# A change to a kernel

A Trainium2 kernel in raw Bass. Each change is traced through the code before it is run; then its result is given, and at the end why.

## The inputs

From the reference program:

~~~python
kernel_name = 'mk_sandwich_d1_jaxref_r8_bac0d4'
_drawn_inputs = setup_inputs
def setup_inputs(seed: int=0):
    np.random.seed(seed)
    _w = jnp.asarray
    def _L0_attn_setup():
        import jax, jax.numpy as jnp
        import numpy as np
        import math
        B, L, D, H = (2, 256, 128, 16)
        def _log_sparse_mask(L):
            m = np.zeros((L, L), dtype=bool)
            for i in range(L):
                for k in range(int(math.log2(i + 1)) + 1):
                    j = i - 2 ** k
                    if j >= 0:
                        m[i, j] = True
                m[i, i] = True
            return m
        key = jax.random.key(seed)
        ks = jax.random.split(key, 9)
        s = 0.02
        return {'x': jax.random.normal(ks[0], (B, L, D), dtype=jnp.float32), 'Wq': jax.random.normal(ks[1], (D, D), dtype=jnp.float32) * s, 'bq': jnp.zeros((D,), dtype=jnp.float32), 'Wk': jax.random.normal(ks[2], (D, D), dtype=jnp.float32) * s, 'bk': jnp.zeros((D,), dtype=jnp.float32), 'Wv': jax.random.normal(ks[3], (D, D), dtype=jnp.float32) * s, 'bv': jnp.zeros((D,), dtype=jnp.float32), 'Wo': jax.random.normal(ks[4], (D, D), dtype=jnp.float32) * s, 'bo': jnp.zeros((D,), dtype=jnp.float32)}
    _L0_attn_in = _L0_attn_setup()
    def _L0_ffn_setup():
        import jax, jax.numpy as jnp
        import numpy as np
        import math
        BETA = 0.9
        THRESHOLD = 1.0
        NUM_STEPS = 5
        ALPHA = 2.0
        @jax.custom_vjp
        def spike_fn(u):
            return (u > 0).astype(u.dtype)
        def _spike_fwd(u):
            return (spike_fn(u), u)
        def _spike_bwd(u, g):
            s = jnp.pi / 2.0 * ALPHA * u
            return (g * (ALPHA / 2.0) / (1.0 + s * s),)
        spike_fn.defvjp(_spike_fwd, _spike_bwd)
        key = jax.random.key(seed)
        k1, k2, k3 = jax.random.split(key, 3)
        n_embd = 128
        x = jax.random.normal(k1, (4, 256, n_embd), dtype=jnp.float32)
        W_fc = jax.random.normal(k2, (4 * n_embd, n_embd), dtype=jnp.float32) / math.sqrt(n_embd)
        W_proj = jax.random.normal(k3, (n_embd, 4 * n_embd), dtype=jnp.float32) / math.sqrt(4 * n_embd)
        return {'x': x, 'W_fc': W_fc, 'W_proj': W_proj}
    _L0_ffn_in = _L0_ffn_setup()
    _d = {'L0_attn_x': _L0_attn_in['x'], 'L0_attn_Wq': _L0_attn_in['Wq'], 'L0_attn_bq': _L0_attn_in['bq'], 'L0_attn_Wk': _L0_attn_in['Wk'], 'L0_attn_bk': _L0_attn_in['bk'], 'L0_attn_Wv': _L0_attn_in['Wv'], 'L0_attn_bv': _L0_attn_in['bv'], 'L0_attn_Wo': _L0_attn_in['Wo'], 'L0_attn_bo': _L0_attn_in['bo'], 'L0_ffn_W_fc': _L0_ffn_in['W_fc'], 'L0_ffn_W_proj': _L0_ffn_in['W_proj']}
    _x0 = _d['L0_attn_x']
    _d['L0_attn_x'] = jax.random.normal(jax.random.fold_in(jax.random.key(seed), 1), (4, 1024, 128), dtype=_x0.dtype)
    del _x0
    return _d
def setup_inputs(seed=0):
    import zlib
    import numpy as np
    out = dict(_drawn_inputs(seed))
    spreads = {'L0_attn_bq': (0.0, 0.8),
     'L0_attn_bk': (0.0, 0.8),
     'L0_attn_bv': (0.0, 0.1),
     'L0_attn_bo': (0.0, 0.1)}
    factors = {'L0_attn_Wq': 8.0, 'L0_attn_Wk': 8.0}
    for name, (base, spread) in spreads.items():
        noise = np.random.default_rng([zlib.crc32(name.encode()), seed]).standard_normal(out[name].shape)
        drawn = base * np.exp(spread * noise) if base else spread * noise
        out[name] = jnp.asarray(drawn.astype(out[name].dtype))
    for name, factor in factors.items():
        out[name] = (out[name] * factor).astype(out[name].dtype)
    return out
~~~

## The kernel

This version passes the check below.

~~~python
from contextlib import ExitStack
import numpy as np
import concourse.bass as bass
from concourse import mybir
F32 = mybir.dt.float32
F32R = mybir.dt.float32r
ALU = mybir.AluOpType
ACT = mybir.ActivationFunctionType
AX = mybir.AxisListType
BETA, THRESHOLD, STEPS = 0.9, 1.0, 5
EPS = 1e-5
P = 128
PE_ORDER = [
    ("values", 0, 0), ("attention", -1, 1), ("scores", 0, 0), ("scores", 0, 1), ("scores", 0, 2),
    ("turn ff", -1, 0), ("up", -1, 0), ("down", -1, 0), ("turn in", 1, 0), ("turn in", 1, 1),
    ("queries", 1, 0), ("keys", 1, 0), ("turn ff", -1, 1), ("up", -1, 1), ("down", -1, 1),
    ("spread", 0, 0), ("spread", 0, 1), ("attention", 0, 0)]
ACT_ORDER = [
    ("values", 0, 0), ("attention", -1, 1), ("norm mid", -1, 0), ("norm ff", -1, 0),
    ("norm mid", -1, 1), ("turned ff", -1, 0), ("hidden", -1, 0), ("exp", 0, 0),
    ("outputs", -1, 0), ("norm in", 1, 0), ("norm in", 1, 1), ("turned in", 1, 0),
    ("turned in", 1, 1), ("norm ff", -1, 1), ("queries, keys", 1, 0), ("turned ff", -1, 1),
    ("high parts", 0, 0), ("hidden", -1, 1), ("outputs", -1, 1), ("norm out", -1, 0),
    ("norm out", -1, 1), ("attention", 0, 0)]
DVE_ORDER = [
    ("products", 0, 0), ("moments mid", -1, 0), ("products", 0, 1), ("moments ff", -1, 0),
    ("products", 0, 2), ("moments mid", -1, 1), ("moments in", 1, 0), ("moments in", 1, 1),
    ("max and shift", 0, 0), ("moments ff", -1, 1), ("sum of v", 0, 0), ("inverse", 0, 0),
    ("spikes", -1, 0), ("moments out", -1, 0), ("weights * v", 0, 0), ("spikes", -1, 1),
    ("moments out", -1, 1), ("weights * v", 0, 1)]
POOL_ORDER = [
    ("rsqrt mid", -1, 0), ("residual", -1, 0), ("rsqrt ff", -1, 0), ("rsqrt mid", -1, 1),
    ("residual", -1, 1), ("rsqrt in", 1, 0), ("rsqrt in", 1, 1), ("differences", 0, 0),
    ("rsqrt ff", -1, 1), ("normalise", 0, 0), ("low parts", 0, 0), ("rsqrt out", -1, 0),
    ("final", -1, 0), ("merge", 0, 0), ("rsqrt out", -1, 1), ("final", -1, 1), ("merge", 0, 1)]
BANKS = {"values": 2, "queries": 2, "keys": 2, "turn in": 1, "turn ff": 1, "attention": 1,
         "up": 4, "down": 1}
X_ORDER = [(stage, lag, part, BANKS[stage]) for stage, lag, part in PE_ORDER if stage in BANKS]
def spikes_of(y):
    y = np.float32(y)
    mem, spikes = np.float32(0), 0
    for _ in range(STEPS):
        reset = np.float32(mem - np.float32(THRESHOLD) > 0)
        mem = np.float32(np.float32(np.float32(BETA) * mem) + y) - reset * np.float32(THRESHOLD)
        spikes += int(mem - np.float32(THRESHOLD) > 0)
    return spikes
def spike_thresholds():
    found = []
    for n in range(STEPS):
        low, high = np.float32(0), np.float32(2 * THRESHOLD)
        while np.nextafter(low, high) < high:
            middle = np.float32((low + high) / 2)
            if middle in (low, high):
                middle = np.nextafter(low, high)
            low, high = (middle, high) if spikes_of(middle) <= n else (low, middle)
        found.append(float(low))
    return found
def log_sparse_block(nc, x, wq_t, bq, wk_t, bk, wv_t, bv, wo_t, bo, wfc_t, wproj_t, out):
    B, L, D = x.shape
    H = 16
    HD = D // H
    FF = wfc_t.shape[1]
    FB = FF // P
    TB = L // P
    HALF = L // 2
    OFFSETS = [0] + [1 << k for k in range(L.bit_length() - 1)]
    NK = len(OFFSETS)
    SLOTS = NK + 1
    BASE = NK
    PAD = OFFSETS[-1]
    SCALE = 1.0 / float(np.sqrt(HD))
    GROUPS = [range(g, min(g + 4, NK)) for g in range(0, NK, 4)]
    PAIRS = [(k, k + 1) for k in range(0, NK - 1, 2)]
    THRESHOLDS = spike_thresholds()
    SPREADS = []
    for h in range(2):
        t0, t1 = h * TB // 2, (h + 1) * TB // 2
        SPREADS.append([(pair, t, 2) for pair in PAIRS for t in range(t0, t1, 2)]
                       + [((NK - 1,), t, 2) for t in range(t0, t1, 2) if t * P >= PAD]
                       + [((BASE,), t0, TB // 2)])
    NW = 3
    NX = 2
    S0, NS = len(SPREADS[0]), len(SPREADS[0]) + len(SPREADS[1])
    assert D == P and L == 1024 and NS % NW == 0 and SLOTS * P == 3 * 512
    x_rows = x.rearrange("b (i p) d -> b p i d", p=P)
    out_rows = out.rearrange("b (i p) d -> b p i d", p=P)
    ctx = ExitStack()
    with ctx:
        def sb(name, shape, dt=F32):
            return ctx.enter_context(nc.sbuf_tensor(name, shape, dt))
        def pb(name, shape, dt=F32):
            return ctx.enter_context(nc.psum_tensor(name, shape, dt))
        def sem(name):
            return ctx.enter_context(nc.semaphore(name))
        wq_sb, wk_sb, wv_sb, wo_sb = (sb(n, [P, D]) for n in ("wq_sb", "wk_sb", "wv_sb", "wo_sb"))
        wfc_sb = sb("wfc_sb", [P, FF])
        wproj_sb = sb("wproj_sb", [P, FB, D])
        bias_cols = sb("bias_cols", [P, 3])
        bo_row = sb("bo_row", [P, D])
        bo_hi, bo_lo = sb("bo_hi", [P, D], F32R), sb("bo_lo", [P, D], F32R)
        first_row = sb("first_row", [P, P])
        first_row_r = sb("first_row_r", [P, P], F32R)
        ident = sb("ident", [P, P])
        head_sum = sb("head_sum", [P, 2, 32])
        spread = sb("spread", [P, TB, P])
        spread_r = sb("spread_r", [P, TB, P], F32R)
        neg_half = sb("neg_half", [P, TB])
        x_all = sb("x_all", [P, B, TB, D])
        xn_in, xn_ff = sb("xn_in", [P, TB, D]), sb("xn_ff", [P, TB, D])
        xnT_in, xnT_ff = sb("xnT_in", [P, L]), sb("xnT_ff", [P, L])
        qT, kT = sb("qT", [P, L]), sb("kT", [P, L])
        vT = sb("vT", [P, PAD + L])
        v_parts = sb("v_parts", [P, 2])
        v_total = sb("v_total", [P, 1])
        qk = sb("qk", [P, NK, L])
        wv = sb("wv", [P, NK, L])
        s_max, s_sum, z_inv = sb("s_max", [P, P]), sb("s_sum", [P, P]), sb("z_inv", [P, P])
        es = sb("es", [P, SLOTS, P])
        wt = sb("wt", [P, SLOTS, P])
        wt_hi, wt_lo = sb("wt_hi", [P, SLOTS, P], F32R), sb("wt_lo", [P, SLOTS, P], F32R)
        attn = sb("attn", [P, TB, D])
        hid = sb("hid", [P, FB, L])
        y_sb = sb("y_sb", [P, TB, D])
        spikes = sb("spikes", [P, TB, D])
        LN = ("in", "mid", "ff", "out")
        sums = {n: sb(f"sums_{n}", [P, TB, 6]) for n in LN}
        mom = {n: sb(f"mom_{n}", [P, TB, 2]) for n in LN}
        neg_mean = {n: sb(f"neg_mean_{n}", [P, TB]) for n in LN}
        var_eps = {n: sb(f"var_eps_{n}", [P, TB]) for n in LN}
        rstd = {n: sb(f"rstd_{n}", [P, TB]) for n in LN}
        shift = {n: sb(f"shift_{n}", [P, TB]) for n in LN}
        scores = pb("scores", [P, SLOTS, P])
        wbank = [pb(f"wbank{i}", [P, 512]) for i in range(NW)]
        xbank = [pb(f"xbank{i}", [P, 512]) for i in range(NX)]
        NG = len(GROUPS)
        MERGES = [(0, 2, 2), (4, 6, 4), (0, 4, 4), (0, 8, 5)]
        NM = len(MERGES)
        NLOADS = 9
        def first(b):
            return isinstance(b, int) and b == 0
        def fill(stage, b, h=0):
            at = [(name, half) for name, _, half, _ in X_ORDER].index((stage, h))
            step = b - X_ORDER[at][1]
            def banks(it, upto):
                return sum(n for _, lag, _, n in X_ORDER[:upto] if 0 <= it + lag < B)
            if isinstance(step, int):
                return sum(banks(it, len(X_ORDER)) for it in range(-1, step)) + banks(step, at)
            whole = banks(1, len(X_ORDER))
            return (step - 1) * whole + sum(banks(it, len(X_ORDER)) for it in (-1, 0)) + banks(1, at)
        def fill_bank(stage, b, h=0):
            lag = next(lag for name, lag, half, _ in X_ORDER if (name, half) == (stage, h))
            return fill(stage, b if isinstance(b, int) else 1 + lag, h) % NX
        def run(engine, order, stages):
            for it in range(-1, B + 1):
                for stage, lag, part in order:
                    if 0 <= it + lag < B:
                        stages[stage](it + lag, part)
        def per_slot(row):
            return row.unsqueeze(1).to_broadcast([P, NK, P])
        def rows_of(bank):
            return xbank[bank][:, :].rearrange("p (i d) -> p i d", d=D)
        def half_rows(h):
            return slice(4 * h, 4 * h + 4)
        def two_offsets(tokens, step):
            partitions, run = tokens.ap
            return bass.AP(tensor=tokens.tensor, offset=tokens.offset,
                           ap=[list(partitions), [step, 2], list(run)])
        weights_in, bo_in, x_in, stored = sem("weights_in"), sem("bo_in"), sem("x_in"), sem("stored")
        pool_set, dve_set = sem("pool_set"), sem("dve_set")
        ln_sums = {n: sem(f"ln_sums_{n}") for n in LN}
        ln_mom = {n: sem(f"ln_mom_{n}") for n in LN}
        ln_var = {n: sem(f"ln_var_{n}") for n in LN}
        ln_rstd = {n: sem(f"ln_rstd_{n}") for n in LN}
        ln_shift = {n: sem(f"ln_shift_{n}") for n in LN}
        ln_done = {n: sem(f"ln_done_{n}") for n in LN}
        x_filled, x_emptied = sem("x_filled"), sem("x_emptied")
        hid_ready = sem("hid_ready")
        v_summed = sem("v_summed")
        qk_ready = sem("qk_ready")
        scores_ready = sem("scores_ready")
        max_ready, shifted, exp_ready = sem("max_ready"), sem("shifted"), sem("exp_ready")
        sum_ready, z_ready, inv_ready = sem("sum_ready"), sem("z_ready"), sem("inv_ready")
        diff_ready, wt_ready = sem("diff_ready"), sem("wt_ready")
        hi_ready, lo_ready = sem("hi_ready"), sem("lo_ready")
        spread_ready = sem("spread_ready")
        wv_ready = sem("wv_ready")
        merged = sem("merged")
        x1_ready, out_ready = sem("x1_ready"), sem("out_ready")
        spike_step = sem("spike_step")
        block = ctx.enter_context(nc.Block())
        @block.sync
        def _(sp):
            def load_x(b):
                sp.dma_start(x_all[:, b, :, :], x_rows[b, :, :, :]).then_inc(x_in, 16)
            load_x(0)
            loads = [(wq_sb[:, :], wq_t), (wk_sb[:, :], wk_t), (bias_cols[:, 0:1], bq),
                     (bias_cols[:, 1:2], bk), (bias_cols[:, 2:3], bv), (wv_sb[:, :], wv_t),
                     (wo_sb[:, :], wo_t), (wfc_sb[:, :], wfc_t),
                     (wproj_sb[:, :, :], wproj_t.rearrange("(f p) d -> p f d", p=P))]
            assert len(loads) == NLOADS
            for dst, src in loads:
                sp.dma_start(dst, src).then_inc(weights_in, 16)
            sp.wait_ge(pool_set, 1)
            sp.dma_start(bo_row[0:1, :], bo).then_inc(bo_in, 16)
            for b in range(1, B):
                sp.wait_ge(x_in, 16 * b)
                load_x(b)
            for b in range(B):
                for h in range(2):
                    sp.wait_ge(out_ready, 2 * b + h + 1)
                    sp.dma_start(out_rows[b, :, half_rows(h), :], x_all[:, b, half_rows(h), :])\
                        .then_inc(stored, 16)
            sp.wait_ge(stored, 16 * 2 * B)
        @block.gpsimd
        def _(pool):
            g = nc.gpsimd
            g.memset(bo_row[:, :], 0.0).then_inc(pool_set, 1)
            g.memset(ident[:, :], 0.0)
            g.memset(first_row[:, :], 0.0)
            g.memset(head_sum[:, :, :], 1.0)
            g.memset(spread[:, :, :], 0.0)
            g.memset(neg_half[:, :], -0.5).then_inc(pool_set, 1)
            pool.wait_ge(pool_set, 2)
            g.affine_select(out=ident[:, :], in_=ident[:, :], compare_op=ALU.not_equal, fill=1.0,
                            base=0, pattern=[[-1, P]], channel_multiplier=1)
            g.affine_select(out=first_row[:, :], in_=first_row[:, :], compare_op=ALU.not_equal,
                            fill=1.0, base=0, pattern=[[0, P]], channel_multiplier=1)
            g.affine_select(out=head_sum[:, :, :], in_=head_sum[:, :, :], compare_op=ALU.is_ge,
                            fill=0.0, base=0, pattern=[[HD * H, 2], [-HD, 2 * H]],
                            channel_multiplier=1).then_inc(pool_set, 1)
            pool.wait_ge(pool_set, 3)
            g.affine_select(out=head_sum[:, :, :], in_=head_sum[:, :, :], compare_op=ALU.is_ge,
                            fill=0.0, base=HD - 1, pattern=[[-HD * H, 2], [HD, 2 * H]],
                            channel_multiplier=-1)
            for t in range(TB):
                part = spread[:, t, :].rearrange("p (h d) -> p h d", d=HD)
                last = g.affine_select(out=part, in_=part, compare_op=ALU.not_equal, fill=1.0,
                                       base=-H * t, pattern=[[-1, H], [0, HD]], channel_multiplier=1)
            last.then_inc(pool_set, 1)
            def rsqrt(n, b, h):
                pool.wait_ge(ln_var[n], 2 * b + h + 1)
                if not first(b):
                    pool.wait_ge(ln_done[n], 2 * b + h - 1)
                r = half_rows(h)
                g.tensor_tensor(out=rstd[n][:, r], in0=var_eps[n][:, r], in1=neg_half[:, r],
                                op=ALU.pow).then_inc(ln_rstd[n], 1)
                pool.wait_ge(ln_rstd[n], 2 * b + h + 1)
                g.tensor_tensor(out=shift[n][:, r], in0=neg_mean[n][:, r], in1=rstd[n][:, r],
                                op=ALU.mult).then_inc(ln_shift[n], 1)
            def differences(b, h):
                pool.wait_ge(exp_ready, b + 1)
                if not first(b):
                    pool.wait_ge(lo_ready, b)
                g.tensor_tensor(out=wt[:, 0:NK, :], in0=es[:, 0:NK, :], in1=per_slot(es[:, BASE, :]),
                                op=ALU.subtract).then_inc(diff_ready, 1)
            def normalise(b, h):
                pool.wait_ge(inv_ready, b + 1)
                pool.wait_ge(diff_ready, b + 1)
                g.tensor_tensor(out=wt[:, BASE, :], in0=es[:, BASE, :], in1=z_inv[:, :], op=ALU.mult)
                g.tensor_tensor(out=wt[:, 0:NK, :], in0=wt[:, 0:NK, :], in1=per_slot(z_inv[:, :]),
                                op=ALU.mult).then_inc(wt_ready, 1)
            def low_parts(b, h):
                pool.wait_ge(hi_ready, b + 1)
                if not first(b):
                    pool.wait_ge(spread_ready, NS * b)
                g.tensor_tensor(out=wt_lo[:, :, :], in0=wt[:, :, :], in1=wt_hi[:, :, :].bitcast(F32),
                                op=ALU.subtract).then_inc(lo_ready, 1)
            def merge(b, h):
                tok = slice(h * HALF, (h + 1) * HALF)
                for n, (into, other, pairs) in enumerate(MERGES):
                    pool.wait_ge(wv_ready, NS * b + S0 * h + 2 * pairs)
                    if n >= 2:
                        pool.wait_ge(merged, NM * (2 * b + h) + n)
                    g.tensor_tensor(out=wv[:, into:into + 2, tok], in0=wv[:, into:into + 2, tok],
                                    in1=wv[:, other:other + 2, tok], op=ALU.add).then_inc(merged, 1)
            def residual(b, h):
                pool.wait_ge(ln_done["mid"], 2 * b + h + 1)
                r = half_rows(h)
                g.tensor_tensor(out=x_all[:, b, r, :], in0=x_all[:, b, r, :], in1=attn[:, r, :],
                                op=ALU.add).then_inc(x1_ready, 1)
            def final(b, h):
                pool.wait_ge(ln_done["out"], 2 * b + h + 1)
                r = half_rows(h)
                g.tensor_tensor(out=x_all[:, b, r, :], in0=x_all[:, b, r, :], in1=spikes[:, r, :],
                                op=ALU.add).then_inc(out_ready, 1)
            run(pool, POOL_ORDER, {
                "differences": differences, "normalise": normalise, "low parts": low_parts,
                "merge": merge, "residual": residual, "final": final,
                "rsqrt in": lambda b, h: rsqrt("in", b, h), "rsqrt mid": lambda b, h: rsqrt("mid", b, h),
                "rsqrt ff": lambda b, h: rsqrt("ff", b, h), "rsqrt out": lambda b, h: rsqrt("out", b, h)})
        @block.scalar
        def _(act):
            s = nc.scalar
            def empty(stage, b, h, n, dst, func=ACT.Identity, **more):
                act.wait_ge(x_filled, fill(stage, b, h) + n + 1)
                bank = (fill_bank(stage, b, h) + n) % NX
                src = rows_of(bank) if len(dst.shape) == 3 else xbank[bank][:, :]
                s.activation(dst, src, func, **more).then_inc(x_emptied, 1)
            def norm(n, b, h, src, dst):
                act.wait_ge(ln_shift[n], 2 * b + h + 1)
                for i in range(4 * h, 4 * h + 4):
                    row = s.activation(dst[:, i, :], src[:, i, :], ACT.Identity,
                                       bias=shift[n][:, i:i + 1], scale=rstd[n][:, i:i + 1])
                row.then_inc(ln_done[n], 1)
            def norm_in(b, h):
                if not first(b):
                    act.wait_ge(x_filled, fill("turn in", b - 1, h) + 1)
                norm("in", b, h, x_all[:, b, :, :], xn_in)
            def norm_ff(b, h):
                if not first(b):
                    act.wait_ge(x_filled, fill("turn ff", b - 1, h) + 1)
                norm("ff", b, h, x_all[:, b, :, :], xn_ff)
            def turned_in(b, h):
                if not first(b):
                    act.wait_ge(x_filled, fill("values", b - 1) + 2)
                empty("turn in", b, h, 0, xnT_in[:, h * HALF:(h + 1) * HALF])
            def turned_ff(b, h):
                if not first(b):
                    act.wait_ge(x_filled, fill("up", b - 1, h) + FB)
                empty("turn ff", b, h, 0, xnT_ff[:, h * HALF:(h + 1) * HALF])
            def queries_keys(b, h):
                if not first(b):
                    act.wait_ge(qk_ready, NG * b)
                for c, (stage, dst) in enumerate((("queries", qT), ("keys", kT))):
                    for n in range(2):
                        empty(stage, b, 0, n, dst[:, n * HALF:(n + 1) * HALF],
                              bias=bias_cols[:, c:c + 1])
            def values(b, h):
                if not first(b):
                    act.wait_ge(wv_ready, NS * b)
                for n in range(2):
                    empty("values", b, 0, n, vT[:, PAD + n * HALF:PAD + (n + 1) * HALF],
                          bias=bias_cols[:, 2:3], accum_out=v_parts[:, n:n + 1])
            def exponent(b, h):
                act.wait_ge(shifted, b + 1)
                s.activation(es[:, :, :], es[:, :, :], ACT.Exp, scale=SCALE).then_inc(exp_ready, 1)
            def high_parts(b, h):
                act.wait_ge(wt_ready, b + 1)
                if not first(b):
                    act.wait_ge(spread_ready, NS * b)
                s.activation(wt_hi[:, :, :], wt[:, :, :], ACT.Identity).then_inc(hi_ready, 1)
            def attention_rows(b, h):
                if not first(b):
                    act.wait_ge(x1_ready, 2 * b + h - 1)
                empty("attention", b, h, 0, attn[:, half_rows(h), :])
            def hidden(b, h):
                if not first(b):
                    act.wait_ge(x_filled, fill("down", b - 1, h) + 1)
                part = [hid[:, f, h * HALF:(h + 1) * HALF] for f in range(FB)]
                for f in range(FB + 1):
                    if f < FB:
                        empty("up", b, h, f, part[f], ACT.Relu)
                    if f >= 1:
                        act.wait_ge(x_emptied, fill("up", b, h) + f)
                        s.activation(part[f - 1], part[f - 1], ACT.Square).then_inc(hid_ready, 1)
            def outputs(b, h):
                if not first(b):
                    act.wait_ge(spike_step, STEPS * (2 * b + h - 1))
                empty("down", b, h, 0, y_sb[:, half_rows(h), :])
            act.wait_ge(weights_in, 16 * NLOADS)
            run(act, ACT_ORDER, {
                "values": values, "queries, keys": queries_keys, "turned in": turned_in,
                "turned ff": turned_ff, "norm in": norm_in, "norm ff": norm_ff,
                "norm mid": lambda b, h: norm("mid", b, h, attn, attn),
                "norm out": lambda b, h: norm("out", b, h, spikes, spikes),
                "exp": exponent, "high parts": high_parts, "attention": attention_rows,
                "hidden": hidden, "outputs": outputs})
        @block.vector
        def _(dve):
            v = nc.vector
            def moments(n, b, h, src, eps):
                at, r = 2 * b + h + 1, half_rows(h)
                if not first(b):
                    dve.wait_ge(ln_mom[n], at - 2)
                for i in range(4 * h, 4 * h + 4):
                    last = v.bn_stats(sums[n][:, i, :], src[:, i, :])
                last.then_inc(ln_sums[n], 1)
                dve.wait_ge(ln_sums[n], at)
                if not first(b):
                    dve.wait_ge(ln_var[n], at - 2)
                for i in range(4 * h, 4 * h + 4):
                    last = v.bn_aggr(mom[n][:, i, :], sums[n][:, i, :])
                last.then_inc(ln_mom[n], 1)
                dve.wait_ge(ln_mom[n], at)
                if not first(b):
                    dve.wait_ge(ln_shift[n], at - 2)
                v.tensor_scalar(neg_mean[n][:, r], mom[n][:, r, 0], -1.0, None, ALU.mult)
                v.tensor_scalar(var_eps[n][:, r], mom[n][:, r, 1], eps, None, ALU.add)\
                    .then_inc(ln_var[n], 1)
            def products(b, g):
                if g == 0:
                    dve.wait_ge(x_emptied, fill("keys", b) + 2)
                if not first(b):
                    dve.wait_ge(scores_ready, NG * (b - 1) + g + 1)
                for k in GROUPS[g]:
                    o = OFFSETS[k]
                    last = v.tensor_tensor(out=qk[:, k, o:L], in0=qT[:, o:L], in1=kT[:, 0:L - o],
                                           op=ALU.mult)
                last.then_inc(qk_ready, 1)
            def shift_scores(b, h):
                dve.wait_ge(scores_ready, NG * b + NG)
                v.tensor_reduce(s_max[:, :], scores[:, :, :].rearrange("p k t -> p t k"), AX.X,
                                ALU.max).then_inc(max_ready, 1)
                dve.wait_ge(max_ready, b + 1)
                if not first(b):
                    dve.wait_ge(wt_ready, b)
                v.tensor_tensor(out=es[:, :, :], in0=scores[:, :, :],
                                in1=s_max[:, :].unsqueeze(1).to_broadcast([P, SLOTS, P]),
                                op=ALU.subtract).then_inc(shifted, 1)
            def inverse(b, h):
                dve.wait_ge(exp_ready, b + 1)
                v.tensor_reduce(s_sum[:, :], es[:, 0:NK, :].rearrange("p k t -> p t k"), AX.X,
                                ALU.add).then_inc(sum_ready, 1)
                dve.wait_ge(sum_ready, b + 1)
                v.scalar_tensor_tensor(out=s_sum[:, :], in0=es[:, BASE, :], scalar=float(L - NK),
                                       in1=s_sum[:, :], op0=ALU.mult, op1=ALU.add).then_inc(z_ready, 1)
                dve.wait_ge(z_ready, b + 1)
                if not first(b):
                    dve.wait_ge(wt_ready, b)
                v.reciprocal(z_inv[:, :], s_sum[:, :]).then_inc(inv_ready, 1)
            def value_total(b, h):
                dve.wait_ge(x_emptied, fill("values", b) + 2)
                v.tensor_tensor(out=v_total[:, :], in0=v_parts[:, 0:1], in1=v_parts[:, 1:2],
                                op=ALU.add).then_inc(v_summed, 1)
            def weighted_values(b, h):
                dve.wait_ge(x_emptied, fill("values", b) + 2)
                if not first(b):
                    dve.wait_ge(x_filled, fill("attention", b - 1, h) + 1)
                done = NS * b + S0 * h
                for n, (slots, t0, blocks) in enumerate(SPREADS[h]):
                    dve.wait_ge(spread_ready, done + n + 1)
                    lo, hi = t0 * P, (t0 + blocks) * P
                    k, bank = slots[0], wbank[(S0 * h + n) % NW]
                    if len(slots) == 2:
                        back = vT[:, PAD + lo - OFFSETS[k]:PAD + hi - OFFSETS[k]]
                        both = two_offsets(back, OFFSETS[k] - OFFSETS[k + 1])
                        last = v.tensor_tensor(out=wv[:, k:k + 2, lo:hi],
                                               in0=bank[:, :].rearrange("p (k t) -> p k t", k=2),
                                               in1=both, op=ALU.mult)
                    elif k != BASE:
                        last = v.tensor_tensor(out=wv[:, k, lo:hi], in0=bank[:, 0:hi - lo],
                                               in1=vT[:, PAD + lo - OFFSETS[k]:PAD + hi - OFFSETS[k]],
                                               op=ALU.mult)
                    elif lo < PAD:
                        dve.wait_ge(v_summed, b + 1)
                        last = v.tensor_scalar(wv[:, NK - 1, lo:hi], bank[:, :], v_total[:, 0:1], None,
                                               ALU.mult)
                    else:
                        dve.wait_ge(wv_ready, done + n)
                        last = v.scalar_tensor_tensor(out=wv[:, NK - 1, lo:hi], in0=bank[:, :],
                                                      scalar=v_total[:, 0:1], in1=wv[:, NK - 1, lo:hi],
                                                      op0=ALU.mult, op1=ALU.add)
                    last.then_inc(wv_ready, 1)
            def count_spikes(b, h):
                if not first(b):
                    dve.wait_ge(out_ready, 2 * b + h - 1)
                dve.wait_ge(x_emptied, fill("down", b, h) + 1)
                y, c = y_sb[:, half_rows(h), :], spikes[:, half_rows(h), :]
                for n, threshold in enumerate(THRESHOLDS):
                    if n == 0:
                        last = v.tensor_scalar(c, y, threshold, None, ALU.is_gt)
                    else:
                        dve.wait_ge(spike_step, STEPS * (2 * b + h) + n)
                        last = v.scalar_tensor_tensor(out=c, in0=y, scalar=threshold, in1=c,
                                                      op0=ALU.is_gt, op1=ALU.add)
                    last.then_inc(spike_step, 1)
            def mid_moments(b, h):
                dve.wait_ge(x_emptied, fill("attention", b, h) + 1)
                moments("mid", b, h, attn, EPS)
            def ff_moments(b, h):
                dve.wait_ge(x1_ready, 2 * b + h + 1)
                moments("ff", b, h, x_all[:, b, :, :], EPS)
            def in_moments(b, h):
                dve.wait_ge(x_in, 16 * (b + 1))
                moments("in", b, h, x_all[:, b, :, :], EPS)
            def out_moments(b, h):
                dve.wait_ge(spike_step, STEPS * (2 * b + h + 1))
                moments("out", b, h, spikes, EPS * STEPS ** 2)
            v.memset(vT[:, 0:PAD], 0.0)
            for k in range(1, NK):
                v.memset(qk[:, k, 0:OFFSETS[k]], 0.0)
            v.memset(scores[:, BASE, :], 0.0).then_inc(dve_set, 1)
            dve.wait_ge(pool_set, 4)
            dve.wait_ge(bo_in, 16)
            v.tensor_copy(spread_r[:, :, :], spread[:, :, :])
            v.tensor_copy(first_row_r[:, :], first_row[:, :])
            v.tensor_copy(bo_hi[:, :], bo_row[:, :]).then_inc(dve_set, 1)
            dve.wait_ge(dve_set, 2)
            v.tensor_tensor(out=bo_lo[:, :], in0=bo_row[:, :], in1=bo_hi[:, :].bitcast(F32),
                            op=ALU.subtract).then_inc(dve_set, 1)
            run(dve, DVE_ORDER, {
                "products": products, "max and shift": shift_scores, "sum of v": value_total,
                "inverse": inverse, "weights * v": weighted_values, "spikes": count_spikes,
                "moments in": in_moments, "moments mid": mid_moments, "moments ff": ff_moments,
                "moments out": out_moments})
        @block.tensor
        def _(pe):
            t = nc.tensor
            def bank_for(stage, b, h, n):
                at = fill(stage, b, h) + n - NX + 1
                if not isinstance(at, int) or at >= 1:
                    pe.wait_ge(x_emptied, at)
                return (fill_bank(stage, b, h) + n) % NX
            def turn(stage, norm, b, h, src):
                pe.wait_ge(ln_done[norm], 2 * b + h + 1)
                bank = xbank[bank_for(stage, b, h, 0)]
                for i in range(4):
                    last = t.transpose(bank[:, i * P:(i + 1) * P], src[:, 4 * h + i, :], ident[:, :])
                last.then_inc(x_filled, 1)
            def project(stage, w, b):
                pe.wait_ge(x_emptied, fill("turn in", b, 1) + 1)
                for n in range(2):
                    bank = xbank[bank_for(stage, b, 0, n)]
                    t.matmul(bank[:, :], w[:, :], xnT_in[:, n * HALF:(n + 1) * HALF], start=True,
                             stop=True).then_inc(x_filled, 1)
            def score(b, g):
                pe.wait_ge(qk_ready, NG * b + g + 1)
                if not first(b) and g == 0:
                    pe.wait_ge(shifted, b)
                k0, k1 = GROUPS[g][0], GROUPS[g][-1] + 1
                for half in range(2):
                    for j in range(4):
                        tok = (2 * j + half) * P
                        last = t.matmul(scores[32 * j:32 * j + 32, k0:k1, :], head_sum[:, half, :],
                                        qk[:, k0:k1, tok:tok + P], start=half == 0, stop=half == 1)
                last.then_inc(scores_ready, 1)
            def spread_weights(b, h):
                pe.wait_ge(hi_ready, b + 1)
                pe.wait_ge(lo_ready, b + 1)
                for i, (slots, t0, blocks) in enumerate(SPREADS[h]):
                    n = S0 * h + i
                    if not first(b) or n >= NW:
                        pe.wait_ge(wv_ready, NS * b + n - NW + 1)
                    ks = slice(slots[0], slots[-1] + 1)
                    bank = wbank[n % NW][:, 0:len(slots) * blocks * P]\
                        .rearrange("p (k t) -> p k t", k=len(slots))
                    for i in range(blocks):
                        for part, start in ((wt_hi, True), (wt_lo, False)):
                            last = t.matmul(bank[:, :, i * P:(i + 1) * P], spread_r[:, t0 + i, :],
                                            part[:, ks, :], start=start, stop=not start)
                    last.then_inc(spread_ready, 1)
            def attention_out(b, h):
                bank = bank_for("attention", b, h, 0)
                for part, start in ((bo_hi, True), (bo_lo, False)):
                    t.matmul(rows_of(bank), first_row_r[:, :],
                             part[:, :].unsqueeze(1).to_broadcast([P, 4, D]), start=start, stop=False)
                pe.wait_ge(merged, NM * (2 * b + h + 1))
                pe.wait_ge(wv_ready, NS * b + (NS if h else S0))
                for i in range(4):
                    tok = (4 * h + i) * P
                    for k in (0, 1, NK - 1):
                        last = t.matmul(xbank[bank][:, i * P:(i + 1) * P], wv[:, k, tok:tok + P],
                                        wo_sb[:, :], start=False, stop=i == 3 and k == NK - 1)
                last.then_inc(x_filled, 1)
            def feed_forward_up(b, h):
                pe.wait_ge(x_emptied, fill("turn ff", b, h) + 1)
                for f in range(FB):
                    bank = xbank[bank_for("up", b, h, f)]
                    t.matmul(bank[:, :], wfc_sb[:, f * P:(f + 1) * P],
                             xnT_ff[:, h * HALF:(h + 1) * HALF], start=True, stop=True)\
                        .then_inc(x_filled, 1)
            def feed_forward_down(b, h):
                bank = xbank[bank_for("down", b, h, 0)]
                pe.wait_ge(hid_ready, FB * (2 * b + h + 1))
                for i in range(4):
                    tok = (4 * h + i) * P
                    for f in range(FB):
                        last = t.matmul(bank[:, i * P:(i + 1) * P], hid[:, f, tok:tok + P],
                                        wproj_sb[:, f, :], start=f == 0, stop=f == FB - 1)
                last.then_inc(x_filled, 1)
            pe.wait_ge(pool_set, 4)
            pe.wait_ge(weights_in, 16 * NLOADS)
            pe.wait_ge(dve_set, 3)
            run(pe, PE_ORDER, {
                "values": lambda b, h: project("values", wv_sb, b),
                "queries": lambda b, h: project("queries", wq_sb, b),
                "keys": lambda b, h: project("keys", wk_sb, b),
                "turn in": lambda b, h: turn("turn in", "in", b, h, xn_in),
                "turn ff": lambda b, h: turn("turn ff", "ff", b, h, xn_ff),
                "scores": score, "spread": spread_weights, "attention": attention_out,
                "up": feed_forward_up, "down": feed_forward_down})
def kernel(L0_attn_x, L0_attn_Wq, L0_attn_bq, L0_attn_Wk, L0_attn_bk, L0_attn_Wv, L0_attn_bv,
           L0_attn_Wo, L0_attn_bo, L0_ffn_W_fc, L0_ffn_W_proj):
    import concourse.bacc as bacc
    from concourse.bass_utils import run_bass_kernel_spmd
    col = lambda a: np.asarray(a).reshape(-1, 1)
    laid = {
        "x": np.asarray(L0_attn_x),
        "wq_t": np.asarray(L0_attn_Wq).T, "bq": col(L0_attn_bq),
        "wk_t": np.asarray(L0_attn_Wk).T, "bk": col(L0_attn_bk),
        "wv_t": np.asarray(L0_attn_Wv).T, "bv": col(L0_attn_bv),
        "wo_t": np.asarray(L0_attn_Wo).T, "bo": np.asarray(L0_attn_bo).reshape(1, -1),
        "wfc_t": np.asarray(L0_ffn_W_fc).T, "wproj_t": np.asarray(L0_ffn_W_proj).T,
    }
    laid = {n: np.ascontiguousarray(a) for n, a in laid.items()}
    nc = bacc.Bacc("TRN2", target_bir_lowering=False, num_devices=1)
    args = [nc.dram_tensor(n, a.shape, F32, kind="ExternalInput").ap() for n, a in laid.items()]
    out = nc.dram_tensor("out", laid["x"].shape, F32, kind="ExternalOutput").ap()
    log_sparse_block(nc, *args, out)
    result = run_bass_kernel_spmd(nc, [laid], core_ids=[0])
    return result.results[0]["out"]
~~~

## The check

Each version is built for the chip and then run in the instruction-level simulator with its race detector on. The run must end, and the outputs must be finite and agree with the reference within bounds. A version can fail by a data race, a semaphore race, a deadlock, NaN or inf, wrong values, a read of memory that it has not written, or a refusal by the build. The simulator fills memory that was never written with NaN and refuses most reads of bytes that still belong to an earlier tile. The race detector takes semaphore waits and drains, with what follows from them, as order. Queue order serves between TensorE's matmuls and transposes, except in the row-tile case below; on another engine it does not order a compute instruction's write after an earlier compute instruction's read, whatever the distance. It also counts as data races, when nothing orders them, two engines on one PSUM bank and 32-partition quadrant, reads included; two matmuls from different row tiles of one tiling mode into one bank and quadrant; and two Pool instructions in which different Q7 cores both read or both write the same 16 partitions, the cores being counted from each operand's start partition. A wait on an engine's compute instruction covers its earlier compute instructions. Most reads of SBUF or PSUM bytes last written under another tensor's name are refused, padding included.

## Change 1, to the kernel above

~~~diff
--- before.py
+++ after.py
@@ -20,18 +20,18 @@
     ("norm mid", -1, 1), ("turned ff", -1, 0), ("hidden", -1, 0), ("exp", 0, 0),
     ("outputs", -1, 0), ("norm in", 1, 0), ("norm in", 1, 1), ("turned in", 1, 0),
     ("turned in", 1, 1), ("norm ff", -1, 1), ("queries, keys", 1, 0), ("turned ff", -1, 1),
-    ("high parts", 0, 0), ("hidden", -1, 1), ("outputs", -1, 1), ("norm out", -1, 0),
+    ("rounded", 0, 0), ("rounded", 0, 1), ("hidden", -1, 1), ("outputs", -1, 1), ("norm out", -1, 0),
     ("norm out", -1, 1), ("attention", 0, 0)]
 DVE_ORDER = [
     ("products", 0, 0), ("moments mid", -1, 0), ("products", 0, 1), ("moments ff", -1, 0),
     ("products", 0, 2), ("moments mid", -1, 1), ("moments in", 1, 0), ("moments in", 1, 1),
     ("max and shift", 0, 0), ("moments ff", -1, 1), ("sum of v", 0, 0), ("inverse", 0, 0),
-    ("spikes", -1, 0), ("moments out", -1, 0), ("weights * v", 0, 0), ("spikes", -1, 1),
+    ("spikes", -1, 0), ("moments out", -1, 0), ("rests", 0, 0), ("weights * v", 0, 0), ("spikes", -1, 1),
     ("moments out", -1, 1), ("weights * v", 0, 1)]
 POOL_ORDER = [
     ("rsqrt mid", -1, 0), ("residual", -1, 0), ("rsqrt ff", -1, 0), ("rsqrt mid", -1, 1),
     ("residual", -1, 1), ("rsqrt in", 1, 0), ("rsqrt in", 1, 1), ("differences", 0, 0),
-    ("rsqrt ff", -1, 1), ("normalise", 0, 0), ("low parts", 0, 0), ("rsqrt out", -1, 0),
+    ("rsqrt ff", -1, 1), ("normalise", 0, 0), ("rests", 0, 1), ("rsqrt out", -1, 0),
     ("final", -1, 0), ("merge", 0, 0), ("rsqrt out", -1, 1), ("final", -1, 1), ("merge", 0, 1)]
 BANKS = {"values": 2, "queries": 2, "keys": 2, "turn in": 1, "turn ff": 1, "attention": 1,
          "up": 4, "down": 1}
@@ -102,8 +102,8 @@
         first_row_r = sb("first_row_r", [P, P], F32R)
         ident = sb("ident", [P, P])
         head_sum = sb("head_sum", [P, 2, 32])
-        spread = sb("spread", [P, TB, P])
-        spread_r = sb("spread_r", [P, TB, P], F32R)
+        spread = sb("spread", [P, TB // 2, P])
+        spread_r = sb("spread_r", [P, TB // 2, P], F32R)
         neg_half = sb("neg_half", [P, TB])
         x_all = sb("x_all", [P, B, TB, D])
         xn_in, xn_ff = sb("xn_in", [P, TB, D]), sb("xn_ff", [P, TB, D])
@@ -117,7 +117,7 @@
         s_max, s_sum, z_inv = sb("s_max", [P, P]), sb("s_sum", [P, P]), sb("z_inv", [P, P])
         es = sb("es", [P, SLOTS, P])
         wt = sb("wt", [P, SLOTS, P])
-        wt_hi, wt_lo = sb("wt_hi", [P, SLOTS, P], F32R), sb("wt_lo", [P, SLOTS, P], F32R)
+        wt_parts = sb("wt_parts", [P, 2, SLOTS, P], F32R)
         attn = sb("attn", [P, TB, D])
         hid = sb("hid", [P, FB, L])
         y_sb = sb("y_sb", [P, TB, D])
@@ -159,6 +159,12 @@
             return row.unsqueeze(1).to_broadcast([P, NK, P])
         def rows_of(bank):
             return xbank[bank][:, :].rearrange("p (i d) -> p i d", d=D)
+        def packed_rows(packed, h):
+            return packed[h * P // 2:(h + 1) * P // 2, :, :]
+        def rounded_rows(h):
+            return wt_parts[h * P // 2:(h + 1) * P // 2, h, :, :]
+        def rest_rows(h):
+            return wt_parts[(1 - h) * P // 2:(2 - h) * P // 2, h, :, :]
         def half_rows(h):
             return slice(4 * h, 4 * h + 4)
         def two_offsets(tokens, step):
@@ -181,7 +187,8 @@
         max_ready, shifted, exp_ready = sem("max_ready"), sem("shifted"), sem("exp_ready")
         sum_ready, z_ready, inv_ready = sem("sum_ready"), sem("z_ready"), sem("inv_ready")
         diff_ready, wt_ready = sem("diff_ready"), sem("wt_ready")
-        hi_ready, lo_ready = sem("hi_ready"), sem("lo_ready")
+        hi_ready = sem("hi_ready")
+        lo_ready = [sem("lo_ready_0"), sem("lo_ready_1")]
         spread_ready = sem("spread_ready")
         wv_ready = sem("wv_ready")
         merged = sem("merged")
@@ -232,11 +239,14 @@
             g.affine_select(out=head_sum[:, :, :], in_=head_sum[:, :, :], compare_op=ALU.is_ge,
                             fill=0.0, base=HD - 1, pattern=[[-HD * H, 2], [HD, 2 * H]],
                             channel_multiplier=-1)
-            for t in range(TB):
-                part = spread[:, t, :].rearrange("p (h d) -> p h d", d=HD)
-                last = g.affine_select(out=part, in_=part, compare_op=ALU.not_equal, fill=1.0,
-                                       base=-H * t, pattern=[[-1, H], [0, HD]], channel_multiplier=1)
-            last.then_inc(pool_set, 1)
+            for half in range(2):
+                for t in range(TB // 2):
+                    part = spread[:, t, :].rearrange("p (h d) -> p h d", d=HD)
+                    last = g.affine_select(out=part, in_=part, compare_op=ALU.not_equal, fill=1.0,
+                                           base=-H * t - half * P // 2, pattern=[[-1, H], [0, HD]],
+                                           channel_multiplier=1)
+                last.then_inc(pool_set, 1)
+                pool.wait_ge(pool_set, 4 + half)
             def rsqrt(n, b, h):
                 pool.wait_ge(ln_var[n], 2 * b + h + 1)
                 if not first(b):
@@ -250,7 +260,8 @@
             def differences(b, h):
                 pool.wait_ge(exp_ready, b + 1)
                 if not first(b):
-                    pool.wait_ge(lo_ready, b)
+                    pool.wait_ge(lo_ready[0], b)
+                    pool.wait_ge(lo_ready[1], b)
                 g.tensor_tensor(out=wt[:, 0:NK, :], in0=es[:, 0:NK, :], in1=per_slot(es[:, BASE, :]),
                                 op=ALU.subtract).then_inc(diff_ready, 1)
             def normalise(b, h):
@@ -260,11 +271,12 @@
                 g.tensor_tensor(out=wt[:, 0:NK, :], in0=wt[:, 0:NK, :], in1=per_slot(z_inv[:, :]),
                                 op=ALU.mult).then_inc(wt_ready, 1)
             def low_parts(b, h):
-                pool.wait_ge(hi_ready, b + 1)
-                if not first(b):
-                    pool.wait_ge(spread_ready, NS * b)
-                g.tensor_tensor(out=wt_lo[:, :, :], in0=wt[:, :, :], in1=wt_hi[:, :, :].bitcast(F32),
-                                op=ALU.subtract).then_inc(lo_ready, 1)
+                pool.wait_ge(hi_ready, 2 * b + h + 1)
+                if not first(b):
+                    pool.wait_ge(spread_ready, NS * (b - 1) + (NS if h else S0))
+                g.tensor_tensor(out=rest_rows(h), in0=packed_rows(wt, h),
+                                in1=rounded_rows(h).bitcast(F32),
+                                op=ALU.subtract).then_inc(lo_ready[h], 1)
             def merge(b, h):
                 tok = slice(h * HALF, (h + 1) * HALF)
                 for n, (into, other, pairs) in enumerate(MERGES):
@@ -284,7 +296,7 @@
                 g.tensor_tensor(out=x_all[:, b, r, :], in0=x_all[:, b, r, :], in1=spikes[:, r, :],
                                 op=ALU.add).then_inc(out_ready, 1)
             run(pool, POOL_ORDER, {
-                "differences": differences, "normalise": normalise, "low parts": low_parts,
+                "differences": differences, "normalise": normalise, "rests": low_parts,
                 "merge": merge, "residual": residual, "final": final,
                 "rsqrt in": lambda b, h: rsqrt("in", b, h), "rsqrt mid": lambda b, h: rsqrt("mid", b, h),
                 "rsqrt ff": lambda b, h: rsqrt("ff", b, h), "rsqrt out": lambda b, h: rsqrt("out", b, h)})
@@ -337,8 +349,8 @@
             def high_parts(b, h):
                 act.wait_ge(wt_ready, b + 1)
                 if not first(b):
-                    act.wait_ge(spread_ready, NS * b)
-                s.activation(wt_hi[:, :, :], wt[:, :, :], ACT.Identity).then_inc(hi_ready, 1)
+                    act.wait_ge(spread_ready, NS * (b - 1) + (NS if h else S0))
+                s.activation(rounded_rows(h), packed_rows(wt, h), ACT.Identity).then_inc(hi_ready, 1)
             def attention_rows(b, h):
                 if not first(b):
                     act.wait_ge(x1_ready, 2 * b + h - 1)
@@ -363,7 +375,7 @@
                 "turned ff": turned_ff, "norm in": norm_in, "norm ff": norm_ff,
                 "norm mid": lambda b, h: norm("mid", b, h, attn, attn),
                 "norm out": lambda b, h: norm("out", b, h, spikes, spikes),
-                "exp": exponent, "high parts": high_parts, "attention": attention_rows,
+                "exp": exponent, "rounded": high_parts, "attention": attention_rows,
                 "hidden": hidden, "outputs": outputs})
         @block.vector
         def _(dve):
@@ -418,6 +430,13 @@
                 if not first(b):
                     dve.wait_ge(wt_ready, b)
                 v.reciprocal(z_inv[:, :], s_sum[:, :]).then_inc(inv_ready, 1)
+            def low_parts(b, h):
+                dve.wait_ge(hi_ready, 2 * b + h + 1)
+                if not first(b):
+                    dve.wait_ge(spread_ready, NS * (b - 1) + (NS if h else S0))
+                v.tensor_tensor(out=rest_rows(h), in0=packed_rows(wt, h),
+                                in1=rounded_rows(h).bitcast(F32),
+                                op=ALU.subtract).then_inc(lo_ready[h], 1)
             def value_total(b, h):
                 dve.wait_ge(x_emptied, fill("values", b) + 2)
                 v.tensor_tensor(out=v_total[:, :], in0=v_parts[:, 0:1], in1=v_parts[:, 1:2],
@@ -480,7 +499,7 @@
             for k in range(1, NK):
                 v.memset(qk[:, k, 0:OFFSETS[k]], 0.0)
             v.memset(scores[:, BASE, :], 0.0).then_inc(dve_set, 1)
-            dve.wait_ge(pool_set, 4)
+            dve.wait_ge(pool_set, 5)
             dve.wait_ge(bo_in, 16)
             v.tensor_copy(spread_r[:, :, :], spread[:, :, :])
             v.tensor_copy(first_row_r[:, :], first_row[:, :])
@@ -490,7 +509,7 @@
                             op=ALU.subtract).then_inc(dve_set, 1)
             run(dve, DVE_ORDER, {
                 "products": products, "max and shift": shift_scores, "sum of v": value_total,
-                "inverse": inverse, "weights * v": weighted_values, "spikes": count_spikes,
+                "inverse": inverse, "rests": low_parts, "weights * v": weighted_values, "spikes": count_spikes,
                 "moments in": in_moments, "moments mid": mid_moments, "moments ff": ff_moments,
                 "moments out": out_moments})
         @block.tensor
@@ -525,8 +544,8 @@
                                         qk[:, k0:k1, tok:tok + P], start=half == 0, stop=half == 1)
                 last.then_inc(scores_ready, 1)
             def spread_weights(b, h):
-                pe.wait_ge(hi_ready, b + 1)
-                pe.wait_ge(lo_ready, b + 1)
+                pe.wait_ge(hi_ready, 2 * b + h + 1)
+                pe.wait_ge(lo_ready[h], b + 1)
                 for i, (slots, t0, blocks) in enumerate(SPREADS[h]):
                     n = S0 * h + i
                     if not first(b) or n >= NW:
@@ -535,9 +554,9 @@
                     bank = wbank[n % NW][:, 0:len(slots) * blocks * P]\
                         .rearrange("p (k t) -> p k t", k=len(slots))
                     for i in range(blocks):
-                        for part, start in ((wt_hi, True), (wt_lo, False)):
-                            last = t.matmul(bank[:, :, i * P:(i + 1) * P], spread_r[:, t0 + i, :],
-                                            part[:, ks, :], start=start, stop=not start)
+                        last = t.matmul(bank[:, :, i * P:(i + 1) * P],
+                                        spread_r[:, (t0 + i) % (TB // 2), :],
+                                        wt_parts[:, h, ks, :], start=True, stop=True)
                     last.then_inc(spread_ready, 1)
             def attention_out(b, h):
                 bank = bank_for("attention", b, h, 0)
@@ -568,7 +587,7 @@
                         last = t.matmul(bank[:, i * P:(i + 1) * P], hid[:, f, tok:tok + P],
                                         wproj_sb[:, f, :], start=f == 0, stop=f == FB - 1)
                 last.then_inc(x_filled, 1)
-            pe.wait_ge(pool_set, 4)
+            pe.wait_ge(pool_set, 5)
             pe.wait_ge(weights_in, 16 * NLOADS)
             pe.wait_ge(dve_set, 3)
             run(pe, PE_ORDER, {
~~~

### Trace

1. Hunks in order.
- ACT_ORDER: "high parts" becomes "rounded" halves 0 and 1.
- DVE_ORDER gains ("rests", 0, 0); POOL_ORDER runs ("rests", 0, 1).
- `spread`, `spread_r` shrink to [128, 4, 128].
- `wt_hi`, `wt_lo` become `wt_parts` [128, 2, 12, 128] F32R, the same 12288 bytes per partition.
- Helpers `packed_rows`, `rounded_rows`, `rest_rows`.
- `lo_ready` becomes two semaphores; `hi_ready` counts two per batch.
- `spread` built in two passes; `pool_set` ends at 5.
- `differences` waits on both `lo_ready`.
- Pool `low_parts` and ACT `high_parts` work on 64 partitions, with new `spread_ready` counts.
- New DVE `low_parts`; DVE and PE start at `pool_set` 5.
- `spread_weights`: one matmul per block, on `wt_parts[:, h, ks, :]`.

2. Constants. L = 1024, bit_length 11, OFFSETS has 11 entries, NK = 11, SLOTS = 12, PAD = 512, five PAIRS. Half 0: 10 pair entries, no single entry (t*P < 512), one BASE entry, S0 = 11. Half 1: 10 + 2 + 1 = 13. NS = 24, divisible by NW = 3 as asserted.

3. Layout of the scores. In `score`, `tok = (2 * j + half) * P` writes partitions 32j..32j+31. The `head_sum` selects keep p + 128·half − 8c ≥ 0 and 7 − p − 128·half + 8c ≥ 0, so column c = p/8 + 16·half. Token block t, head hd sits at partition 16t + hd. Blocks 0-3 occupy partitions 0-63 and blocks 4-7 partitions 64-127, which match `packed_rows(wt, h)`.

4. The new `spread`. Pass `half` fills 1 where p − 16t − 64·half − hd = 0, for t in 0..3. So `spread[:, t]` has ones at p = 16t+hd and p = 64+16t+hd. `not_equal` keeps the input elsewhere, so pass 1 retains the ones of pass 0. Is the re-read ordered? `pool_set` is 3 before the loop; the last select of pass 0 raises it to 4, `pool.wait_ge(pool_set, 4)` follows and covers earlier instructions. Pass 1 gives 5, which DVE and PE await. Ordered.

5. Values in the matmul. For h = 0, partitions 0-63 of `wt_parts[:, 0]` hold the rounded part of wt[0:64]; `rest_rows(0)` is partitions 64-127 and holds the remainder of the same rows. With `spread_r[:, t % 4]`, the contraction adds hi[16t+hd] and lo at 64+16t+hd: the full weight. For h = 1, rounded is at 64-127 and `rest_rows(1)` is partitions 0-63; block t = 4..7 maps to index 0..3, row 64+16(t−4)+hd = 16t+hd. Correct. All 128 partitions × 12 slots of each half are written under the name `wt_parts` before the read.

6. PSUM flags. Every matmul is `start=True, stop=True`. The Trainium skill, "PSUM — Partial Sum Buffer", states that a first matmul clears the written-bits of the bank and not its data; nothing accumulates here, so earlier blocks in the bank survive. Output is 2×128 columns per matmul, inside one bank.

7. Operand legality of the two subtractions. DVE: inputs `wt[0:64]` and `wt_parts[0:64, 0]` both start at partition 0, output starts at 64. Pool: inputs both start at 64, output at 0. The Trainium skill, "VectorE: DVE Perf Modes", states that the back end compares start partitions of the SBUF inputs; these agree, and the same page models outputs starting in another quadrant than the inputs. All starts are multiples of 32. For a Pool output shifted by 64 partitions the Trainium skill does not say whether the build accepts it; this remains a risk, with no line showing a refusal.

8. Counts for `wt_parts`. `hi_ready` goes 2b+1 after half 0, 2b+2 after half 1. b = 0: DVE waits 1, Pool waits 2; PE waits hi 1 and `lo_ready[0]` 1, then hi 2 and `lo_ready[1]` 1. b = 3: 7, 8, and lo 4. Overwrite of half h waits `spread_ready` ≥ 24(b−1)+11 or 24b: b = 1 gives 11 and 24, b = 3 gives 59 and 72. These are the last PE reads of `wt_parts[:, 0]` and `[:, 1]` of batch b−1. Each semaphore has one incrementing engine. ACT's overwrite of `rounded_rows(h)` against the previous `low_parts` read: that `spread_ready` count follows PE's wait on `lo_ready[h]` ≥ b. Covered transitively.

9. `wt` overwrite. `differences(b)` waits both `lo_ready` ≥ b; those follow `hi_ready`, so the ACT, DVE and Pool reads of batch b−1 are finished. `normalise` writes `wt[:, BASE]` after `diff_ready`. DVE's read of `wt` follows hi ← `wt_ready` b+1, which covers both normalise writes. No gap.

10. The Pool core rule. Pool `low_parts(b, 1)` reads partitions 64-127 and writes 0-63 with cores 0-3, counted from each operand's start. Full-width instructions serve 64-127 with cores 4-7, and use cores 0-3 on 0-63, so only the reads can clash. Which Pool instructions are unordered with it?
- Earlier: `pool.wait_ge(hi_ready, 2b+2)` follows ACT's wait on `wt_ready` b+1, raised by the last normalise instruction. All earlier Pool instructions are covered.
- Later: next in POOL_ORDER is `rsqrt("out", b−1, 0)`, which reads all 128 partitions of `var_eps`, `neg_half`. It waits `ln_var["out"]` ≥ 2(b−1)+1 and `ln_done["out"]`.

11. Does that wait follow Pool `low_parts(b, 1)`? `ln_var["out"]` is raised by DVE "moments out" (−1, 0), which stands before "rests" and "weights * v" in DVE_ORDER. Its chain: "spikes" (−1,0) ← `x_emptied` of "down" (−1,0), `out_ready` of an older iteration. PE's wait on `lo_ready[1]` ≥ b+1 comes in "spread" (0,1), after both "down" stages, so it is not in that chain. For it = 1: `low_parts(1,1)` and `rsqrt("out",0,0)` have no wait between them, and `first(0)` drops the `ln_done` wait besides. Cores 0-3 read partitions 64-127 for one; cores 4-7 read the same partitions for the other. The check's rule names partitions, not bytes or tensors, so this pair matches it.

12. It = 0. No lag −1 stages run, so `merge(0,0)` follows `low_parts(0,1)`. It waits `wv_ready` ≥ 4 ← `spread_ready` of half 0 ← `lo_ready[0]`, raised by DVE. PE awaits `lo_ready[1]` only after the 11 half-0 entries. So `merge(0,0)`, reading all 128 partitions of `wv`, is not ordered after Pool `low_parts(0,1)`. Its cores 4-7 read 64-127. The clash appears already in batch 0.

13. Deadlock. DVE "rests" needs ACT "rounded" 0 ← normalise ← DVE "inverse", earlier in DVE order. ACT stages ahead of "rounded" need "moments ff" (−1,1) and "moments in", also earlier. "rounded" 1 needs only `wt_ready` and old spreads. No cycle forms. Space shrinks by 4 KiB; one more semaphore.

14. Weighing. Values, counts and written bytes hold. The unordered pair of Pool instructions, `low_parts(0,1)` with `merge(0,0)`, with different cores reading partitions 64-127, is missing its order on every schedule. A refusal of the shifted Pool output would come earlier but is only possible. The forecast is a data race reported under the Pool core rule.

Verdict before the run: it fails with a data race (chance of passing: 17 in 100).

### Result

The version failed with a data race.

~~~text
RaceCondition: Serialization hazard (Pool instruction with Q7 core 0 reading SBUF partitions 64-79 then Pool instruction with Q7 core 4 reading SBUF partitions 64-79): the earlier instruction is Pool instruction #35 and engine Pool is only synchronized with Pool instructions through #34 when the current instruction issues; two Q7 cores both reading, or both writing, the same 16 SBUF partitions at the same time can corrupt data and hang the Pool engine (seen on trn2 hardware). Make the Pool engine wait for the earlier instruction's completion before it issues the current one.
Earlier instruction:
I-156 :  PL TensorTensor wait:S[hi_ready]>=2 out=[dt.float32r@wt_parts_set+1536:[[3072, 64], [1, 1536]]] in=[dt.float32@wt_set+98304:[[1536, 64], [1, 1536]], dt.float32@wt_parts_set+198144:[[3072, 64], [1, 1536]]] op=AluOpType.subtract  update:S[lo_ready_1]++1
Current instruction:
I-158 :  PL TensorTensor wait:S[wv_ready]>=4 out=[dt.float32@wv_set:[[11264, 128], [1024, 2], [1, 512]]] in=[dt.float32@wv_set:[[11264, 128], [1024, 2], [1, 512]], dt.float32@wv_set+2048:[[11264, 128], [1024, 2], [1, 512]]] op=AluOpType.add  update:S[merged]++1
~~~

## Trying a fix

Step 12 found it: instruction #35, I-156, is Pool `low_parts(0, 1)`, whose core 0 reads partitions 64-79; I-158, `merge(0, 0)` behind `wv_ready` >= 4, reads them with core 4. Pool needs a wait on `lo_ready[1]`, which also closes step 11's pair.

~~~diff
--- before.py
+++ after.py
@@ -278,4 +278,5 @@
                                 in1=rounded_rows(h).bitcast(F32),
                                 op=ALU.subtract).then_inc(lo_ready[h], 1)
+                pool.wait_ge(lo_ready[h], b + 1)
             def merge(b, h):
                 tok = slice(h * HALF, (h + 1) * HALF)
~~~

Pool waits for its own subtraction of batch b before any later Pool instruction, so `merge` and `rsqrt` are ordered after it in every batch. Earlier Pool work is already covered through `hi_ready` and `wt_ready`. The count is b + 1, since only half 1 raises `lo_ready[1]`, once per batch; the awaited instruction is already issued, so no cycle forms. A later fault hidden by this stop, in ordering or values of batches 1 to 3, remains the main risk. Chance of passing: 90 in 100.

The patched version passed the check.

The run confirms that the wait cures the fault, which a chip could meet as well; the patched version was not run on a chip. Every half and part of change 1 stays. Given up is the overlap of Pool's half-1 subtraction with the next Pool instruction. The wait also makes the one on `lo_ready[1]` in `differences` redundant. The run does not test the `rsqrt` pair separately; its order follows from the code.

## Why change 1 failed

The deciding rule is the check's: Pool's cores are counted from each operand's start partition, and two cores may not both read, or both write, the same 16 partitions unordered. In the kernel before change 1 `low_parts` used full 128-partition operands, so each core kept its own 16. The Trainium skill, "GPSIMD Engine Reference", confirms that consecutive Pool instructions are no barrier between cores. Neither version was run on a chip here.

The trace in hindsight. One detail is false: step 6 gives 2×128 output columns per matmul, which holds for the pair entries only; the one-slot and `BASE` entries write 128, still inside one bank, so nothing follows from it. Step 12 decided it, using the core count of step 10. Recounted: S0 = 11, NS = 24, waits 11/24 and 59/72 hold. Step 7's doubt is settled for the build: the Pool output shifted by 64 partitions was accepted, and the patched version keeps it. The second pair of step 11, with `rsqrt("out",0,0)`, was not reported because the run stopped earlier.

To carry over. When a change gives a Pool instruction an operand that starts at a partition other than 0, work out which cores serve which 16 partitions. Then check that every Pool instruction in which a different core also reads, or also writes, the same 16 partitions is ordered with it by a semaphore wait or a drain, including in the first trip where lagged stages drop out.
